# Vector-engine schedule: degree reciprocals computed between the two node passes, and the second pass's scale-and-add rewritten per chunk

A Trainium2 kernel in raw Bass, reviewed for correctness before it was run.

## The reference

~~~python
import numpy as np
import jax
import jax.numpy as jnp
def _softmax(x, axis=-1):
    return jax.nn.softmax(x, axis=axis)
def _gelu(x):
    return jax.nn.gelu(x, approximate=True)
def _silu(x):
    return jax.nn.silu(x)
def _sigmoid(x):
    return jax.nn.sigmoid(x)
def _layernorm(x, axis=-1, eps=1e-05):
    m = jnp.mean(x, axis=axis, keepdims=True)
    v = jnp.var(x, axis=axis, keepdims=True)
    return (x - m) / jnp.sqrt(v + eps)
def _scatter_add(tgt, idx, src, axis=0):
    return tgt.at[idx].add(src)
def _segment_sum(src, seg, n):
    return jax.ops.segment_sum(src, seg, n)
kernel_name = 'mk_gnn_preln_d2_gnn_r64_35de19'
def setup_inputs(seed: int=0):
    np.random.seed(seed)
    _w = jnp.asarray
    def _rec_inputs():
        import jax
        import jax.numpy as jnp
        _gk = jax.random.key(seed)
        x = -0.0003713 + 1 * jax.random.normal(jax.random.fold_in(_gk, 1), (50000, 128), jnp.float32)
        src = jax.random.randint(jax.random.fold_in(_gk, 2), (25000,), 0, 50000, jnp.int32)
        dst = jnp.minimum((50000 * jax.random.uniform(jax.random.fold_in(_gk, 3), (25000,)) ** 2.0).astype(jnp.int32), 49999)
        _o = jnp.argsort(dst, stable=True)
        src = src[_o]
        dst = dst[_o]
        edge_attr_128 = 5.93493e-05 + 1.00006 * jax.random.normal(jax.random.fold_in(_gk, 11), (25000, 128), jnp.float32)
        return (x, src, dst, edge_attr_128)
    x, src, dst, edge_attr_128 = _rec_inputs()
    def _L0_gnn_setup():
        import jax, jax.numpy as jnp
        import numpy as np
        N_NODES = 100000
        N_EDGES = 25000
        D_IN = 128
        D_OUT = 128
        key = jax.random.key(seed)
        k1, k2, k3, k4 = jax.random.split(key, 4)
        node_feature = jax.random.normal(k1, (N_NODES, D_IN), dtype=jnp.float32)
        scale = 1.0 / np.sqrt(D_IN)
        W_l = jax.random.normal(k2, (D_OUT, D_IN), dtype=jnp.float32) * scale
        W_r = jax.random.normal(k3, (D_OUT, D_IN), dtype=jnp.float32) * scale
        edge_index = jax.random.randint(k4, (2, N_EDGES), 0, N_NODES, dtype=jnp.int64)
        return {'node_feature': node_feature, 'W_l': W_l, 'W_r': W_r, 'edge_index': edge_index}
    _L0_gnn_all = _L0_gnn_setup()
    _L0_gnn_in = {k: v for k, v in _L0_gnn_all.items() if k in ('W_l', 'W_r')}
    del _L0_gnn_all
    def _L1_gnn_setup():
        import jax, jax.numpy as jnp
        import numpy as np
        N_NODES = 50000
        N_EDGES = 9375
        D = 128
        BN_EPS = 1e-05
        def _linear_init(key, fan_in, fan_out):
            kw, kb = jax.random.split(key)
            bound = 1.0 / np.sqrt(fan_in)
            W = jax.random.uniform(kw, (fan_in, fan_out), minval=-bound, maxval=bound, dtype=jnp.float32)
            b = jax.random.uniform(kb, (fan_out,), minval=-bound, maxval=bound, dtype=jnp.float32)
            return (W, b)
        def _bn(h, gamma, beta):
            mean = jnp.mean(h, axis=0)
            var = jnp.var(h, axis=0)
            return (h - mean) * jax.lax.rsqrt(var + BN_EPS) * gamma + beta
        key = jax.random.key(seed)
        ks = jax.random.split(key, 8)
        x = jax.random.normal(ks[0], (N_NODES, D), dtype=jnp.float32)
        edge_index = jax.random.randint(ks[1], (2, N_EDGES), 0, N_NODES, dtype=jnp.int32)
        edge_attr = jax.random.normal(ks[2], (N_EDGES, D), dtype=jnp.float32)
        W1, b1 = _linear_init(ks[3], 2 * D, D)
        W2, b2 = _linear_init(ks[4], D, D)
        W3, b3 = _linear_init(ks[5], D, D)
        g1 = jnp.ones((D,), jnp.float32)
        be1 = jnp.zeros((D,), jnp.float32)
        g2 = jnp.ones((D,), jnp.float32)
        be2 = jnp.zeros((D,), jnp.float32)
        return {'x': x, 'edge_index': edge_index, 'edge_attr': edge_attr, 'W1': W1, 'b1': b1, 'g1': g1, 'be1': be1, 'W2': W2, 'b2': b2, 'g2': g2, 'be2': be2, 'W3': W3, 'b3': b3}
    _L1_gnn_all = _L1_gnn_setup()
    _L1_gnn_in = {k: v for k, v in _L1_gnn_all.items() if k in ('W1', 'b1', 'g1', 'be1', 'W2', 'b2', 'g2', 'be2', 'W3', 'b3')}
    del _L1_gnn_all
    return {'x': x, 'src': src, 'dst': dst, 'edge_attr_128': edge_attr_128, 'L0_gnn_W_l': _L0_gnn_in['W_l'], 'L0_gnn_W_r': _L0_gnn_in['W_r'], 'L1_gnn_W1': _L1_gnn_in['W1'], 'L1_gnn_b1': _L1_gnn_in['b1'], 'L1_gnn_g1': _L1_gnn_in['g1'], 'L1_gnn_be1': _L1_gnn_in['be1'], 'L1_gnn_W2': _L1_gnn_in['W2'], 'L1_gnn_b2': _L1_gnn_in['b2'], 'L1_gnn_g2': _L1_gnn_in['g2'], 'L1_gnn_be2': _L1_gnn_in['be2'], 'L1_gnn_W3': _L1_gnn_in['W3'], 'L1_gnn_b3': _L1_gnn_in['b3']}
def reference(x, src, dst, edge_attr_128, L0_gnn_W_l, L0_gnn_W_r, L1_gnn_W1, L1_gnn_b1, L1_gnn_g1, L1_gnn_be1, L1_gnn_W2, L1_gnn_b2, L1_gnn_g2, L1_gnn_be2, L1_gnn_W3, L1_gnn_b3):
    import jax
    import jax.numpy as jnp
    def _L0_gnn_ref(node_feature, W_l, W_r, edge_index):
        import jax, jax.numpy as jnp
        import numpy as np
        N_NODES = 100000
        N_EDGES = 25000
        D_IN = 128
        D_OUT = 128
        src = edge_index[0]
        dst = edge_index[1]
        n = node_feature.shape[0]
        msg = node_feature[src]
        summed = jax.ops.segment_sum(msg, dst, num_segments=n)
        deg = jax.ops.segment_sum(jnp.ones((src.shape[0],), dtype=node_feature.dtype), dst, num_segments=n)
        agg = summed / jnp.maximum(deg, 1.0)[:, None]
        return agg @ W_l.T + node_feature @ W_r.T
    def _L1_gnn_ref(x, edge_index, edge_attr, W1, b1, g1, be1, W2, b2, g2, be2, W3, b3):
        import jax, jax.numpy as jnp
        import numpy as np
        N_NODES = 50000
        N_EDGES = 9375
        D = 128
        BN_EPS = 1e-05
        def _linear_init(key, fan_in, fan_out):
            kw, kb = jax.random.split(key)
            bound = 1.0 / np.sqrt(fan_in)
            W = jax.random.uniform(kw, (fan_in, fan_out), minval=-bound, maxval=bound, dtype=jnp.float32)
            b = jax.random.uniform(kb, (fan_out,), minval=-bound, maxval=bound, dtype=jnp.float32)
            return (W, b)
        def _bn(h, gamma, beta):
            mean = jnp.mean(h, axis=0)
            var = jnp.var(h, axis=0)
            return (h - mean) * jax.lax.rsqrt(var + BN_EPS) * gamma + beta
        src = edge_index[0]
        agg = jax.ops.segment_sum(edge_attr, src, num_segments=x.shape[0])
        h = jnp.concatenate([x, agg], axis=1)
        h = _bn(jax.nn.silu(h @ W1 + b1), g1, be1)
        h = _bn(jax.nn.silu(h @ W2 + b2), g2, be2)
        return h @ W3 + b3
    edge_index = jnp.stack([src, dst])
    h = jnp.maximum(_layernorm(x, axis=-1), 0.0)
    x = x + _L0_gnn_ref(h, L0_gnn_W_l, L0_gnn_W_r, edge_index)
    h = jnp.maximum(_layernorm(x, axis=-1), 0.0)
    x = x + _L1_gnn_ref(h, edge_index, edge_attr_128, L1_gnn_W1, L1_gnn_b1, L1_gnn_g1, L1_gnn_be1, L1_gnn_W2, L1_gnn_b2, L1_gnn_g2, L1_gnn_be2, L1_gnn_W3, L1_gnn_b3)
    return x
_drawn_inputs = setup_inputs
def setup_inputs(seed=0):
    import zlib
    import numpy as np
    out = dict(_drawn_inputs(seed))
    spreads = {'L1_gnn_g1': (1.0, 0.2),
     'L1_gnn_be1': (0.0, 0.8),
     'L1_gnn_g2': (1.0, 0.2),
     'L1_gnn_be2': (0.0, 0.1)}
    factors = {'L1_gnn_b1': 8.0, 'L1_gnn_b2': 7.475}
    for name, (base, spread) in spreads.items():
        noise = np.random.default_rng([zlib.crc32(name.encode()), seed]).standard_normal(out[name].shape)
        drawn = base * np.exp(spread * noise) if base else spread * noise
        out[name] = jnp.asarray(drawn.astype(out[name].dtype))
    for name, factor in factors.items():
        out[name] = (out[name] * factor).astype(out[name].dtype)
    return out
~~~

## The kernel before

This version passed the check below.

Parts that the change does not touch are left out, as marked.

~~~python
from contextlib import ExitStack
import concourse.bass as bass
from concourse import mybir
P = 128
ROWS = 4
GROUP = P * ROWS
CHUNKS = 2 * ROWS
ROUND = 2 * GROUP
def this(sem, par, i, inc=1):
    return sem[par], (i + 1) * inc
def two_ago(sem, par, i, inc=1):
    return sem[par], i * inc
def last(sem, par, i, inc=1):
    return sem[1 - par], (i + par) * inc
def gnn_layers(nc, x, src, dst, edge_attr, WlT, WrT, W1, b1, g1, be1, W2, b2, g2, be2, W3, b3, out):
    fp32 = mybir.dt.float32
    fp16 = mybir.dt.float16
    i32 = mybir.dt.int32
    u32 = mybir.dt.uint32
    ALU = mybir.AluOpType
    ACT = mybir.ActivationFunctionType
    N, D = x.shape
    E = src.shape[0]
    EPS = 1e-5
    POOL_H = 2
    ACT_A = 7
    RF = N // ROUND
    IT = RF // 2
    NODE_TAIL = [P, (N - RF * ROUND - GROUP) // ROWS]
    EDGE_TAIL = (E - RF * GROUP) // ROWS
    assert RF % 2 == 0 and E // GROUP == RF and GROUP + NODE_TAIL[1] * ROWS == N - RF * ROUND
    assert EDGE_TAIL * ROWS == E - RF * GROUP and 0 < EDGE_TAIL <= P and 0 < NODE_TAIL[1] <= P
    KEPT = 16
    KEPT_LATER = 21
    SPILLED = IT - KEPT
    assert 3 <= SPILLED <= KEPT < KEPT_LATER == IT - 3 and KEPT_LATER % 2 == 1
    FETCHED = 2 * (KEPT_LATER - KEPT)
    assert FETCHED == 1 + (KEPT_LATER - 3) // 2
    ACC_ROWS = 3 * P * -(-(N + GROUP) // (3 * P))
    ZPARTS = 12
    ZREP = 2
    ZCOLS = ACC_ROWS * D // P // RF // ZREP
    assert ZCOLS * RF * ZREP * P == ACC_ROWS * D and RF == 4 * ZPARTS
    COLS = (RF + 1) * CHUNKS
# ... lines 45 to 52 left out
    acc1 = nc.dram_tensor("acc1", (ACC_ROWS, D), fp32).ap()
    acc2 = nc.dram_tensor("acc2", (ACC_ROWS, D), fp32).ap()
    y_dram = nc.dram_tensor("y_dram", (N, D), fp32).ap()
    x1_dram = nc.dram_tensor("x1_dram", (N, D), fp32).ap()
    z_dram = nc.dram_tensor("z_dram", (RF - 2 * KEPT + 1, P, ROUND), fp32).ap()
    zz_dram = nc.dram_tensor("zz_dram", (RF - 2 * KEPT_LATER + 1, P, ROUND), fp32).ap()
    zy_dram = nc.dram_tensor("zy_dram", (RF - 2 * KEPT_LATER + 1, P, ROUND), fp32).ap()
# ... lines 60 to 71 left out
    with ctx:
        def sb(name, shape, dt=fp32):
            return ctx.enter_context(nc.sbuf_tensor(name, shape, dt))
        def sem(name):
            return ctx.enter_context(nc.semaphore(name))
# ... lines 77 to 89 left out
        src_tab = sb("src_tab", [P, RF + 1, 2, ROWS])
        rdeg = sb("rdeg", [P, COLS])
        xin = sb("xin", [P, 2, CHUNKS, D])
        zT = sb("zT", [P, 2 * KEPT_LATER, ROUND])
        zflat = zT[:, :, :].rearrange("p r c -> p (r c)")
        taken = [2 * KEPT * ROUND]
        def part(shape, dt=fp32):
            n = 1
# ... lines 98 to 108 left out
        order = part([P, ROWS, P])
        aux = part([P, 2, CHUNKS, D])
        table_ints = aux[:, :, :, :].rearrange("p a c d -> p (a c d)").bitcast(i32)
        IC = (RF + 1) * ROWS
        raw = table_ints[:, 0:2 * IC].rearrange("p (k c) -> p k c", k=2)
        ints = table_ints[:, 2 * IC:4 * IC].rearrange("p (k c) -> p k c", k=2)
        res = sb("res", [P, 2, CHUNKS, D])
        hT = sb("hT", [P, 2, CHUNKS, P])
        rows = part([P, 2, ROWS, D])
        hE = part([P, 2, ROWS, D])
# ... lines 119 to 139 left out
        ps = ctx.enter_context(nc.psum_tensor("ps", [P, 8, 512], fp32))
# ... lines 141 to 143 left out
        psV = ps[:, 5, :].rearrange("p (j c) -> p j c", c=P)
        psH = ps[:, 6, 0:COLS]
        psB = ps[:, 7, :]
        ps2 = [ps[:, 2 * k:2 * k + 2, :].rearrange("p b (j c) -> p (b j) c", c=P) for k in range(2)]
# ... lines 148 to 161 left out
        A = phase("a", common + " normed x_loaded icol_loaded h_ready")
        H = phase("h", "columns ready_p ready_c used")
        B = phase("b", common + " y_loaded a_loaded z_copied z_stored")
        C = phase("c", "transposed added silu stats stored")
        F = phase("f", "product silu stats stored")
        G = phase("g", "scaled product done stored")
# ... lines 168 to 177 left out
        block = ctx.enter_context(nc.Block())
        def pieces(tail):
            return [(slice(0, ROWS), NODE_TAIL[0]), (slice(ROWS, CHUNKS), NODE_TAIL[1])] if tail else \
                [(slice(0, CHUNKS), P)]
        def chunk_parts(tail):
            return [(c, NODE_TAIL[c // ROWS] if tail else P) for c in range(CHUNKS)]
        def edge_parts(tail):
            return EDGE_TAIL if tail else P
        def flat(t, par, c, p):
            return t[0:p, par, c, :].rearrange("p c d -> p (c d)")
        def rounds(eng, body, lo=0, hi=IT):
# ... lines 189 to 191 left out
            if hi > lo + 1:
                with eng.Fori(lo + 1, hi) as i:
                    for par in range(2):
                        body(i, par, False)
        def sweep(eng, body, bounds, wide=False):
            def fixed(r):
                return (r // 2, r % 2, r == RF, sum(b <= r // 2 for b in bounds)) if 0 <= r <= RF else None
            n = 4 if wide else 3
            def peeled(lo, hi):
# ... lines 201 to 223 left out
        def acc2_pair(i, odd):
            return xin if odd or (type(i) is int and i >= KEPT_LATER) else res
        def z_later(i, par):
            if type(i) is int and i >= KEPT_LATER:
                return (hT if i % 2 else res)[:, par, :, :]
            return kept(i, par)
        def x1_place(i, par):
            if type(i) is int and not 2 <= i < IT - 1:
                return (xin if i in (0, IT - 1) else res)[:, par, :, :]
            return kept(i - 2, par)
        def kept(i, par):
            return zT[:, 2 * i + par, :].rearrange("p (c q) -> p c q", q=P)
        def place_a(i, par, late):
            return (2 * (i - SPILLED) + par, kept(i - SPILLED, par)) if late else \
                (2 * (i + KEPT) + par, kept(i + KEPT - SPILLED, par))
        def round_a_of(i, par, tail, late):
            return RF if tail else place_a(i, par, late)[0]
        def rows_a(i, par, tail, late):
            return xin[:, par, :, :] if tail else place_a(i, par, late)[1]
        def spilled(d, t, tail):
            if not tail:
                return [(d, t.rearrange("p c q -> p (c q)"))]
            d = d.rearrange("f (c q) -> f c q", q=P)
            return [(d[:, c, 0:p], t[:, c, 0:p]) for c, p in pieces(True)]
        @block.sync
        def _(sp):
# ... lines 250 to 284 left out
            def store_a(i, par, tail, late):
                if not tail:
                    sp.dma_start(acc2_z[2 * i + par], zeros[:, :].unsqueeze(1).broadcast_to([P, ZREP, ZCOLS]))\
                        .then_inc(s_zero2, 16)
                if tail or not late:
                    sp.wait_ge(*this(A["added"], par, i))
                    store_nodes(res[:, par, :, :] if tail else rows_a(i, par, tail, late), y_v,
                                round_a_of(i, par, tail, late), tail, A["stored"][par])
                else:
# ... lines 294 to 302 left out
            def clear_acc1():
                sp.wait_ge(s_zeros, 1)
                for k in range(ZPARTS):
                    sp.dma_start(acc1_z[k], zeros[:, :].unsqueeze(1).broadcast_to([P, 4 * ZREP, ZCOLS]))\
                        .then_inc(s_zero1, 16)
            load_a(0, 0, False, False)
            load_a(0, 1, False, False)
            clear_acc1()
            sweep(sp, step_a, (SPILLED,), wide=True)
            store_a(IT, 0, True, True)
            def load_b_nodes(i, par, tail, spill):
                r = 2 * i + par
                sp.wait_ge(*two_ago(B["added"], par, i))
                load_nodes(aux[:, par, :, :], acc1_v, r, tail, B["a_loaded"][par])
                if spill:
                    load_nodes(xin[:, par, :, :], y_v, r, tail, B["y_loaded"][par])
            def load_b_edges(i, par, tail, spill):
                r = 2 * i + par
                src_i, ea = (src[RF * GROUP:E], ea_v[1]) if tail else (src_row[r], ea_v[0][r])
# ... lines 322 to 328 left out
            def step_b(before, now, after, ahead):
                i, par, tail, spill = now
                if ahead:
                    load_b_nodes(*ahead)
                sp.wait_ge(*this(B["added"], par, i))
                store_nodes(res[:, par, :, :], x1_v, 2 * i + par, tail, B["stored"][par])
                if ahead:
                    load_b_edges(*ahead)
            all_stored(A["stored"], KEPT)
            sp.wait_ge(*this(s_sc1, 0, IT, 64))
            sp.wait_ge(*this(s_sc1, 1, IT - 1, 64))
            sp.wait_ge(*this(A["transposed"], 0, IT))
            sp.wait_ge(*this(A["targets"], 0, IT))
            for par in range(2):
                load_b_nodes(0, par, False, 0)
                load_b_edges(0, par, False, 0)
            sweep(sp, step_b, (KEPT,), wide=True)
            sp.wait_ge(*this(s_sc2, 0, IT, 64))
            sp.wait_ge(*this(s_sc2, 1, IT - 1, 64))
            sp.wait_ge(*this(B["stored"], 1, IT - 1, 16))
            sp.wait_ge(B["stored"][0], 16 * (IT + 2))
            all_stored(B["z_stored"], KEPT)
            def load_c(i, odd, par, tail=False):
                load_nodes(acc2_pair(i, odd)[:, par, :, :], acc2_v, 2 * i + par, tail, acc2_loaded[odd][par])
# ... lines 353 to 363 left out
            def fetch(k):
                sp.dma_start(zT[:, 2 * KEPT + k, :], z_dram[k]).then_inc(s_fetched, 16)
            for i in range(2):
                for par in range(2):
                    load_c(i, i % 2, par)
            fetch(0)
            for par in range(2):
                load_late(z_dram, KEPT, KEPT_LATER, par, False, z_later(KEPT_LATER, par))
                reload_c(2, 1, 0, par)
            with sp.Fori(0, (KEPT_LATER - 3) // 2) as k:
# ... lines 374 to 380 left out
            for i, par, tail in late_rounds():
                nxt = i + 1 if (i, par) != (IT - 1, 1) else None
                if nxt and nxt <= IT and not (nxt == IT and par):
                    if i == KEPT_LATER:
                        sp.wait_ge(C["transposed"][par], i)
                    else:
                        sp.wait_ge(C["stored"][par], 16 * (i - KEPT_LATER))
                    load_late(z_dram, KEPT, nxt, par, nxt == IT, z_later(nxt, par))
                    sp.wait_ge(*this(C["transposed"], par, i))
                    load_c(nxt, nxt % 2, par, nxt == IT)
# ... lines 391 to 397 left out
            for par in range(2):
                load_x1(0, 0, par)
            before = None
            for i, par, tail in late_rounds():
                store_z(F, zy_dram, i, par, tail)
# ... lines 403 to 410 left out
            def store_out(i, par, tail=False):
                sp.wait_ge(*this(G["done"], par, i))
                store_nodes(x1_place(i, par), out_v, 2 * i + par, tail, G["stored"][par])
            def step_g(i, half, odd, par):
# ... lines 415 to 424 left out
            for i, par, tail in late_rounds():
                load_late(zy_dram, KEPT_LATER, i, par, tail, kept(i - KEPT_LATER, par))
            doubled(sp, step_g, 9, KEPT_LATER)
            for par in range(2):
# ... lines 429 to 438 left out
        def _(pool):
# ... lines 440 to 456 left out
            def gather(i, par, tail):
# ... lines 458 to 460 left out
                for j in range(ROWS):
                    pool.indirect_dma_start(
                        rows[0:p, par, j, :], None, x,
                        bass.IndirectOffsetOnAxis(ap=icol[0:p, par, j:j + 1], axis=0))\
                        .then_inc(A["rows_loaded"][par], 16)
            def scatter(ph, acc, s_sc, i, par, tail):
# ... lines 467 to 470 left out
                for j in range(ROWS):
                    pool.indirect_dma_start(
                        acc, bass.IndirectOffsetOnAxis(ap=target[0:p, par, j:j + 1], axis=0),
                        vrow[0:p, par, j, :], None, compute_op=ALU.add).then_inc(s_sc[par], 16)
            def histogram(i, par, tail):
                p = edge_parts(tail)
                hold(*two_ago(H["used"], par, i))
                hold(*this(H["columns"], par, i))
                for j in range(POOL_H):
                    ins = nc.gpsimd.tensor_scalar(hotp[0:p, par, j, :], iota_p[0:p, :], cols[0:p, par, 2, j:j + 1],
                                                  None, ALU.is_equal)
                ins.then_inc(H["ready_p"][par], 1)
            gather(0, 0, False)
# ... lines 484 to 503 left out
        def _(act):
# ... lines 505 to 512 left out
            def normalise(ph, t, to, i, par, tail, chunks):
                for c, p in chunk_parts(tail)[:chunks]:
                    k = ROWS + c
                    ins = nc.scalar.activation(to[0:p, c, :], t[0:p, c, :], ACT.Identity,
                                               bias=nm[0:p, par, k:k + 1], scale=rs[0:p, par, k:k + 1])
                ins.then_inc(ph["act_normed"][par], 1)
            def relu(ph, i, par, tail):
                act.wait_ge(*this(ph["transposed"], par, i))
                act.wait_ge(*two_ago(ph["product"], par, i))
                for c, p in pieces(tail):
                    ins = nc.scalar.activation(hT[:, par, c, 0:p], psR[:, c, 0:p], ACT.Relu)
                ins.then_inc(ph["relu"][par], 1)
# ... lines 525 to 535 left out
            def body_a(before, now, after):
# ... lines 537 to 544 left out
                act.wait_ge(*two_ago(A["transposed"], par, i))
                normalise(A, rows_a(i, par, tail, late), aux[:, par, :, :], i, par, tail, ACT_A)
                copy_sums(A, i, par, tail)
                relu(A, i, par, tail)
                copy_v(A, s_sc1, i, par, tail)
                root(A, after)
            root(A, (0, 0))
            sweep(act, body_a, (SPILLED,))
            def copy_z(i, par, tail, spill):
                act.wait_ge(*this(B["product"], par, i))
                for c, p in pieces(tail):
                    z = hT[:, par, c, 0:p] if spill else kept(i, par)[:, c, 0:p]
                    ins = nc.scalar.activation(z, psQ[:, c, 0:p], ACT.Copy)
                ins.then_inc(B["z_copied"][par], 1)
                if spill:
                    act.wait_ge(*this(B["z_copied"], par, i))
                    for d, t in spilled(z_dram[2 * (i - KEPT) + par], hT[:, par, :, :], tail):
                        act.dma_start(d, t).then_inc(B["z_stored"][par], 16)
            def body_b(before, now, after):
                i, par, tail, spill = now
                act.wait_ge(*this(B["nm_ready"], par, i))
                act.wait_ge(*last(B["transposed"], par, i))
                normalise(B, res[:, par, :, :], normed_b, i, par, tail, CHUNKS)
                if before:
                    copy_z(*before)
                copy_sums(B, i, par, tail)
                if spill:
                    act.wait_ge(B["z_stored"][par], (i - KEPT) * 16)
                relu(B, i, par, tail)
                root(B, after)
                copy_v(B, s_sc2, i, par, tail)
            act.wait_ge(s_w, 16 * 13)
            root(B, (0, 0))
            sweep(act, body_b, (KEPT,))
            copy_z(IT, 0, True, 1)
            def silu_c(i, par, tail):
                act.wait_ge(*this(C["added"], par, i))
                for c, p in pieces(tail):
                    t = z_later(i, par)[:, c, 0:p]
                    ins = nc.scalar.activation(t, t, ACT.Silu, bias=vecs[:, 0:1])
# ... lines 585 to 595 left out
            def silu_f(i, par, tail):
                act.wait_ge(*this(F["product"], par, i))
                for c, p in pieces(tail):
                    ins = nc.scalar.activation(z_later(i, par)[:, c, 0:p], ps2[par][:, c, 0:p], ACT.Silu,
                                               bias=bn[:, 0, 7:8])
# ... lines 601 to 604 left out
            bn_root(1)
            act.wait_ge(s_bn[1], 6)
            act.wait_ge(F["stored"][0], 16 * (IT - KEPT_LATER + 2))
            act.wait_ge(F["stored"][1], 16 * (IT - KEPT_LATER))
            def scale_g(i, par, tail):
                is_late = type(i) is int and i >= KEPT_LATER
                if is_late:
                    act.wait_ge(*late(i, par, tail, 3))
                act.wait_ge(*two_ago(G["product"], par, i))
                z = kept(i - KEPT_LATER if is_late else i, par)
                for c, p in pieces(tail):
                    ins = nc.scalar.activation(hT[:, par, c, 0:p], z[:, c, 0:p], ACT.Identity,
                                               bias=bn[:, 1, 6:7], scale=bn[:, 1, 4:5])
                ins.then_inc(G["scaled"][par], 1)
            rounds(act, scale_g, 0, KEPT_LATER)
            for r in late_rounds():
                scale_g(*r)
        @block.vector
        def _(dve):
            done = [0]
            def link(ins):
                done[0] += 1
                ins.then_inc(s_chain, 1)
                dve.wait_ge(s_chain, done[0])
            nc.vector.memset(eps[:, :], EPS).then_inc(s_eps, 1)
            nc.vector.memset(zeros[:, :], 0.0).then_inc(s_zeros, 1)
            nc.vector.memset(hots, 0.0).then_inc(s_z0, 1)
            link(nc.vector.memset(mv[:, :, :, :], 1.0))
            dve.wait_ge(s_z0, 2)
            dve.wait_ge(s_idx, 64)
            dve.wait_ge(s_const, 5)
            for k, tab in enumerate((dst_tab, src_tab)):
                r3 = raw[:, k, :].rearrange("p (r j) -> p r j", j=ROWS)
                link(nc.vector.tensor_copy(tab[:, :, 0, :], r3))
                for j in range(ROWS):
                    ins = nc.vector.tensor_scalar(tab[:, :, 1, j], tab[:, :, 0, j], -1.0, dump[:, j:j + 1],
                                                  ALU.mult, ALU.add)
                link(ins)
            link(nc.vector.tensor_scalar(ints[:, 0, :], raw[:, 0, :], 2, P - 1, ALU.logical_shift_right,
                                         ALU.bitwise_and))
            nc.vector.tensor_copy(dst_tab[:, :, 2, :], ints[:, 0, :].rearrange("p (r j) -> p r j", j=ROWS))
            link(nc.vector.tensor_scalar(ints[:, 1, :], raw[:, 0, :], 9, None, ALU.logical_shift_right))
            link(nc.vector.tensor_scalar(ints[:, 0, :], raw[:, 0, :], ROWS - 1, None, ALU.bitwise_and))
            link(nc.vector.scalar_tensor_tensor(
                dst_tab[:, :, 3, :], ints[:, 1, :].rearrange("p (r j) -> p r j", j=ROWS), float(ROWS),
                ints[:, 0, :].rearrange("p (r j) -> p r j", j=ROWS), ALU.mult, ALU.add))
            chain = {"at": 0, "n": 0}
            def link_(ins):
                chain["n"] += 1
                ins.then_inc(s_chain, 1)
                dve.wait_ge(s_chain, chain["at"] + chain["n"])
            def compare(ph, i, par, tail):
                p = edge_parts(tail)
                dve.wait_ge(*this(ph["mv_ready"], par, i))
                dve.wait_ge(*this(ph["row_loaded"], par, i, 16))
                dve.wait_ge(*two_ago(ph["summed"], par, i))
                row = irow[0:p, par, 0:p * ROWS].rearrange("p (q j) -> p j q", j=ROWS)
                for j in range(ROWS):
                    at = j * (j + 1) // 2
                    ins = nc.vector.scalar_tensor_tensor(
                        same[0:p, par, at:at + j + 1, 0:p], row[:, 0:j + 1, :], cols[0:p, par, 0, j:j + 1],
                        order[0:p, ROWS - 1 - j:ROWS, 0:p], ALU.is_equal, ALU.mult,
                        accum_out=count[0:p, par, j:j + 1])
                link_(ins)
                dve.wait_ge(*two_ago(s_sc1 if ph is A else s_sc2, par, i, 64))
                link_(nc.vector.scalar_tensor_tensor(shift[0:p, par, :], count[0:p, par, :], 1.5,
                                                     cols[0:p, par, 1, :], ALU.is_gt, ALU.mult))
                nc.vector.tensor_tensor(target[0:p, par, :], shift[0:p, par, :], cols[0:p, par, 0, :], ALU.add)\
                    .then_inc(ph["targets"][par], 1)
            def chained(body, per):
                def run(before, now, after):
                    chain["at"] = done[0] + (2 * now[0] + now[1]) * per
                    chain["n"] = 0
                    body(before, now, after)
                    assert chain["n"] == per, chain["n"]
                return run
            def histogram(i, par, tail):
                p = edge_parts(tail)
                dve.wait_ge(*two_ago(H["used"], par, i))
                nc.vector.tensor_copy(cols[:, par, :, :], dst_tab[:, 2 * i + par, :, :]).then_inc(H["columns"][par], 1)
                dve.wait_ge(*this(H["columns"], par, i))
                for j in range(POOL_H, ROWS):
                    nc.vector.tensor_scalar(hotp[0:p, par, j, :], iota_p[0:p, :], cols[0:p, par, 2, j:j + 1], None,
                                            ALU.is_equal)
                for j in range(ROWS):
                    ins = nc.vector.tensor_scalar(hotc[0:p, par, j, :], iota_c[0:p, :], cols[0:p, par, 3, j:j + 1],
                                                  None, ALU.is_equal)
                ins.then_inc(H["ready_c"][par], 1)
            rounds(dve, histogram)
            histogram(IT, 0, True)
            dve.wait_ge(*this(H["used"], 0, IT))
            link(nc.vector.tensor_scalar(rdeg[:, :], psH, 1.0, None, ALU.max))
            link(nc.vector.reciprocal(rdeg[:, :], rdeg[:, :]))
            def scales(ph, i, par):
                dve.wait_ge(*this(ph["sd_ready"], par, i))
                link_(nc.vector.reciprocal(rs[:, par, :], sd[:, par, :]))
                link_(nc.vector.scalar_tensor_tensor(nm[:, par, :], mv[:, par, :, 0], -1.0, rs[:, par, :],
                                                     ALU.mult, ALU.mult))
                dve.sem_inc(ph["nm_ready"][par], 1)
            def add_a(i, par, tail, late):
                dve.wait_ge(*this(A["product"], par, i))
                x_t = rows_a(i, par, tail, late)
                y_t = res[:, par, :, :] if tail else x_t
                for c, q in pieces(tail):
                    ins = nc.vector.tensor_tensor(y_t[0:q, c, :], psQ[0:q, c, :], x_t[0:q, c, :], ALU.add)
                ins.then_inc(A["added"][par], 1)
            def body_a(before, now, after):
                i, par, tail, late = now
                p = edge_parts(tail)
                dve.wait_ge(*((A["x_loaded"][0], 16 * (IT + 2)) if tail else this(A["x_loaded"], par, i, 16)))
                x_t = rows_a(i, par, tail, late)
                for c, q in chunk_parts(tail):
                    nc.vector.bn_stats(st6[0:q, par, ROWS + c, :], x_t[0:q, c, :])
                dve.wait_ge(*this(A["rows_loaded"], par, i, 64))
                for j in range(ROWS):
                    ins = nc.vector.bn_stats(st6[0:p, par, j, :], rows[0:p, par, j, :])
                link_(ins)
                nc.vector.tensor_copy(cols[:, par, :, :], dst_tab[:, round_a_of(i, par, tail, late), :, :])
                for c, q in chunk_parts(tail):
                    nc.vector.bn_aggr(mv[0:q, par, ROWS + c, :], st6[0:q, par, ROWS + c, :])
                for j in range(ROWS):
                    ins = nc.vector.bn_aggr(mv[0:p, par, j, :], st6[0:p, par, j, :])
                ins.then_inc(A["mv_ready"][par], 1)
                compare(A, i, par, tail)
                dve.wait_ge(*two_ago(A["h_ready"], par, i))
                dve.wait_ge(*two_ago(A["act_normed"], par, i))
                scales(A, i, par)
                dve.wait_ge(*two_ago(A["transposed"], par, i))
                for c, q in chunk_parts(tail)[ACT_A:]:
                    k = ROWS + c
                    ins = nc.vector.tensor_scalar(aux[0:q, par, c, :], x_t[0:q, c, :], mv[0:q, par, k, 0:1],
                                                  rs[0:q, par, k:k + 1], ALU.subtract, ALU.mult)
                ins.then_inc(A["normed"][par], 1)
                if before:
                    add_a(*before)
            sweep(dve, chained(body_a, 5), (SPILLED,))
            add_a(IT, 0, True, True)
            done[0] += (RF + 1) * 5
            def body_b(before, now, after):
                i, par, tail, spill = now
                r = 2 * i + par
                if spill:
                    dve.wait_ge(B["y_loaded"][par], (i - KEPT + 1) * 16 + (16 if tail else 0))
                dve.wait_ge(*((B["a_loaded"][0], 16 * (IT + 2)) if tail else this(B["a_loaded"], par, i, 16)))
                dve.wait_ge(*two_ago(B["stored"], par, i, 16))
                dve.wait_ge(*two_ago(B["act_normed"], par, i))
                for c, q in pieces(tail):
                    n = c.stop - c.start
                    deg = rdeg[0:q, bass.ds(r * CHUNKS + c.start, n)].unsqueeze(2).broadcast_to([q, n, D])
                    ins = nc.vector.tensor_tensor(res[0:q, par, c, :], aux[0:q, par, c, :], deg, ALU.mult)
                link_(ins)
                for c, q in pieces(tail):
                    y = xin[0:q, par, c, :] if spill else kept(i, par)[0:q, c, :]
                    ins = nc.vector.tensor_tensor(res[0:q, par, c, :], res[0:q, par, c, :], y, ALU.add)
                ins.then_inc(B["added"][par], 1)
                dve.wait_ge(*this(B["added"], par, i))
                for c, q in chunk_parts(tail):
                    ins = nc.vector.bn_stats(st6[0:q, par, ROWS + c, :], res[0:q, par, c, :])
                link_(ins)
                nc.vector.tensor_copy(cols[:, par, 0:2, :], src_tab[:, r, :, :])
                for c, q in chunk_parts(tail):
                    ins = nc.vector.bn_aggr(mv[0:q, par, ROWS + c, :], st6[0:q, par, ROWS + c, :])
                ins.then_inc(B["mv_ready"][par], 1)
                compare(B, i, par, tail)
                scales(B, i, par)
            sweep(dve, chained(body_b, 6), (KEPT,))
            done[0] += (RF + 1) * 6
            def count_batch(ph, i, par, tail, stretch):
                dve.wait_ge(*this(ph["silu"], par, i))
                for n in range(2):
                    p = NODE_TAIL[n] if tail else P
                    c = slice(n * ROWS, (n + 1) * ROWS)
                    ins = nc.vector.bn_stats(bst[:, bass.ds((2 * i + par) * 2 + n, 1), :].rearrange("p a s -> p (a s)"),
                                             z_later(i, par)[:, c, 0:p])
                ins.then_inc(ph["stats"][par], 1)
            def body_c(before, now, after):
                i, par, tail, stretch = now
                dve.wait_ge(*this(C["transposed"], par, i))
                if stretch == 1:
                    dve.wait_ge(s_fetched, 16 * (2 * (i - KEPT) + par + 1))
                if stretch == 2:
                    dve.wait_ge(*late(i, par, tail, 1))
                for c, p in pieces(tail):
                    t = z_later(i, par)[:, c, 0:p]
                    ins = nc.vector.tensor_tensor(t, ps2[par][:, c, 0:p], t, ALU.add)
                ins.then_inc(C["added"][par], 1)
                if before:
                    count_batch(C, *before)
            sweep(dve, body_c, (KEPT, KEPT_LATER))
            count_batch(C, IT, 0, True, 2)
            def fold(k, sems):
                dve.wait_ge(*this(sems, 1, IT - 1))
                dve.wait_ge(*this(sems, 0, IT))
                nc.vector.bn_aggr(bn[:, k, 0:2], bst[:, :, :].rearrange("p a s -> p (a s)")).then_inc(s_bn[k], 1)
                dve.wait_ge(s_bn[k], 2)
                nc.vector.reciprocal(bn[:, k, 3:4], bn[:, k, 2:3]).then_inc(s_bn[k], 1)
                dve.wait_ge(s_bn[k], 3)
                nc.vector.tensor_tensor(bn[:, k, 4:5], bn[:, k, 3:4], vecs[:, 3 * k + 1:3 * k + 2], ALU.mult)\
                    .then_inc(s_bn[k], 1)
                dve.wait_ge(s_bn[k], 4)
                nc.vector.tensor_tensor(bn[:, k, 5:6], bn[:, k, 4:5], bn[:, k, 0:1], ALU.mult).then_inc(s_bn[k], 1)
                dve.wait_ge(s_bn[k], 5)
                nc.vector.tensor_tensor(bn[:, k, 6:7], vecs[:, 3 * k + 2:3 * k + 3], bn[:, k, 5:6], ALU.subtract)\
                    .then_inc(s_bn[k], 1)
            dve.wait_ge(s_w, 16 * 13)
            fold(0, C["stats"])
            nc.vector.tensor_scalar(w2s[:, :], w2[:, :], bn[:, 0, 4:5], None, ALU.mult).then_inc(s_bn[0], 1)
            dve.wait_ge(s_bw, 1)
            nc.vector.tensor_tensor(bn[:, 0, 7:8], psB[:, 0:1], vecs[:, 3:4], ALU.add).then_inc(s_bn[0], 1)
            def body_f(before, now, after):
                count_batch(F, *now)
            sweep(dve, body_f, (KEPT_LATER,))
            fold(1, F["stats"])
            def finish(i, half, odd, par, tail=False):
                dve.wait_ge(x1_loaded[odd][par], 16 * (half + (2 if tail else 1)))
                chain["at"], chain["n"] = done[0] + 2 * i + par, 0
                t = x1_place(i, par)
                for c, q in pieces(tail):
                    b3c = b3b[0:q, :].unsqueeze(1).broadcast_to([q, c.stop - c.start, D])
                    ins = nc.vector.tensor_tensor(t[0:q, c, :], t[0:q, c, :], b3c, ALU.add)
                link_(ins)
                dve.wait_ge(*this(G["product"], par, i))
                for c, q in pieces(tail):
                    ins = nc.vector.tensor_tensor(t[0:q, c, :], t[0:q, c, :], ps2[par][0:q, c, :], ALU.add)
                ins.then_inc(G["done"][par], 1)
            for i in range(3):
                for par in range(2):
                    finish(i, i // 2, i % 2, par)
            doubled(dve, finish, 3, IT - 1)
            for i, par, tail in late_rounds()[4:]:
                finish(i, i // 2, i % 2, par, tail)
        @block.tensor
        def _(pe):
            pe.wait_ge(s_const, 5)
            pe.wait_ge(s_w, 16 * 13)
            pe.wait_ge(s_z0, 1)
            nc.tensor.matmul(psH, hotp[:, 0, 0, :], hotc[:, 0, 0, :], start=True, stop=False).then_inc(s_z0, 1)
            def count_edges(i, par, tail):
                p = edge_parts(tail)
                pe.wait_ge(*this(H["ready_p"], par, i))
                pe.wait_ge(*this(H["ready_c"], par, i))
                for j in range(ROWS):
                    ins = nc.tensor.matmul(psH, hotp[0:p, par, j, :], hotc[0:p, par, j, :], start=False,
                                           stop=bool(tail and j == ROWS - 1))
                ins.then_inc(H["used"][par], 1)
            rounds(pe, count_edges)
            count_edges(IT, 0, True)
            def transposes(t, ps_t, tail):
                for c, p in chunk_parts(tail):
                    ins = nc.tensor.transpose(ps_t[:, c, 0:p], t[0:p, c, :], ident[0:p, 0:p])
                return ins
            def presum(t, par, tail):
                p = edge_parts(tail)
                for j in reversed(range(ROWS)):
                    at = j * (j + 1) // 2
                    ins = nc.tensor.matmul(psA[:, 0:j + 1, 0:p], t[0:p, par, j, :], same[0:p, par, at:at + j + 1, 0:p],
                                           start=(j == ROWS - 1), stop=(j == 0))
# ... lines 862 to 867 left out
            def round_a(i, par, tail):
# ... lines 869 to 874 left out
                pe.wait_ge(*last(A["relu"], par, i))
                transposes(aux[:, par, :, :], psR, tail).then_inc(A["transposed"][par], 1)
                pe.wait_ge(*this(A["sum_copied"], par, i))
                pe.wait_ge(*last(A["v_copied"], par, i))
                edge_product(wl, par, tail).then_inc(A["v_ready"][par], 1)
                pe.wait_ge(*this(A["relu"], par, i))
                pe.wait_ge(*last(A["added"], par, i))
                for c, q in chunk_parts(tail):
                    ins = nc.tensor.matmul(psQ[0:q, c, :], hT[:, par, c, 0:q], wr[:, :], start=True, stop=True)
                ins.then_inc(A["product"][par], 1)
# ... lines 885 to 933 left out
            def round_g(i, par, tail):
                pe.wait_ge(*this(G["scaled"], par, i))
                pe.wait_ge(*two_ago(G["done"], par, i))
                for c, q in chunk_parts(tail):
                    ins = nc.tensor.matmul(ps2[par][0:q, c, :], hT[:, par, c, 0:q], w3[:, :], start=True, stop=True)
                ins.then_inc(G["product"][par], 1)
# ... lines 940 to 943 left out
_ARGS = ["x", "src", "dst", "edge_attr_128", "L0_gnn_W_l", "L0_gnn_W_r", "L1_gnn_W1", "L1_gnn_b1", "L1_gnn_g1",
         "L1_gnn_be1", "L1_gnn_W2", "L1_gnn_b2", "L1_gnn_g2", "L1_gnn_be2", "L1_gnn_W3", "L1_gnn_b3"]
def kernel(**inputs):
# ... lines 947 to 952 left out
    for name in _ARGS:
# ... lines 954 to 958 left out
        args.append(nc.dram_tensor(f"in_{name}_dram", a.shape, _mybir.dt.from_np(a.dtype), kind="ExternalInput").ap())
    shape = tuple(inputs["x"].shape)
    args.append(nc.dram_tensor("out_0_dram", shape, _mybir.dt.float32, kind="ExternalOutput").ap())
# ... lines 962 to 965 left out
~~~

## The change

The Vector engine no longer stops between the degree histogram and phase A. The evacuation of `psH` and its reciprocal into `rdeg` move to just before phase B, the first phase that reads `rdeg`. In phase B, the multiply by the reciprocal degree and the addition of `y` become one `scalar_tensor_tensor` per 128-column chunk, with the degree as a per-partition scalar. This removes a full pass over `res` and one self-wait, so the chained count per round falls from six to five.

~~~diff
--- before.py
+++ after.py
@@ -691,11 +691,8 @@
                                                   None, ALU.is_equal)
                 ins.then_inc(H["ready_c"][par], 1)
             rounds(dve, histogram)
             histogram(IT, 0, True)
-            dve.wait_ge(*this(H["used"], 0, IT))
-            link(nc.vector.tensor_scalar(rdeg[:, :], psH, 1.0, None, ALU.max))
-            link(nc.vector.reciprocal(rdeg[:, :], rdeg[:, :]))
             def scales(ph, i, par):
                 dve.wait_ge(*this(ph["sd_ready"], par, i))
                 link_(nc.vector.reciprocal(rs[:, par, :], sd[:, par, :]))
                 link_(nc.vector.scalar_tensor_tensor(nm[:, par, :], mv[:, par, :, 0], -1.0, rs[:, par, :],
@@ -739,24 +736,24 @@
                     add_a(*before)
             sweep(dve, chained(body_a, 5), (SPILLED,))
             add_a(IT, 0, True, True)
             done[0] += (RF + 1) * 5
+            dve.wait_ge(*this(H["used"], 0, IT))
+            link(nc.vector.tensor_scalar(rdeg[:, :], psH, 1.0, None, ALU.max))
+            link(nc.vector.reciprocal(rdeg[:, :], rdeg[:, :]))
             def body_b(before, now, after):
                 i, par, tail, spill = now
                 r = 2 * i + par
                 if spill:
                     dve.wait_ge(B["y_loaded"][par], (i - KEPT + 1) * 16 + (16 if tail else 0))
                 dve.wait_ge(*((B["a_loaded"][0], 16 * (IT + 2)) if tail else this(B["a_loaded"], par, i, 16)))
                 dve.wait_ge(*two_ago(B["stored"], par, i, 16))
                 dve.wait_ge(*two_ago(B["act_normed"], par, i))
-                for c, q in pieces(tail):
-                    n = c.stop - c.start
-                    deg = rdeg[0:q, bass.ds(r * CHUNKS + c.start, n)].unsqueeze(2).broadcast_to([q, n, D])
-                    ins = nc.vector.tensor_tensor(res[0:q, par, c, :], aux[0:q, par, c, :], deg, ALU.mult)
-                link_(ins)
-                for c, q in pieces(tail):
-                    y = xin[0:q, par, c, :] if spill else kept(i, par)[0:q, c, :]
-                    ins = nc.vector.tensor_tensor(res[0:q, par, c, :], res[0:q, par, c, :], y, ALU.add)
+                y = xin[:, par, :, :] if spill else kept(i, par)
+                for c, q in chunk_parts(tail):
+                    deg = rdeg[0:q, bass.ds(r * CHUNKS + c, 1)]
+                    ins = nc.vector.scalar_tensor_tensor(res[0:q, par, c, :], aux[0:q, par, c, :], deg, y[0:q, c, :],
+                                                         ALU.mult, ALU.add)
                 ins.then_inc(B["added"][par], 1)
                 dve.wait_ge(*this(B["added"], par, i))
                 for c, q in chunk_parts(tail):
                     ins = nc.vector.bn_stats(st6[0:q, par, ROWS + c, :], res[0:q, par, c, :])
@@ -766,10 +763,10 @@
                     ins = nc.vector.bn_aggr(mv[0:q, par, ROWS + c, :], st6[0:q, par, ROWS + c, :])
                 ins.then_inc(B["mv_ready"][par], 1)
                 compare(B, i, par, tail)
                 scales(B, i, par)
-            sweep(dve, chained(body_b, 6), (KEPT,))
-            done[0] += (RF + 1) * 6
+            sweep(dve, chained(body_b, 5), (KEPT,))
+            done[0] += (RF + 1) * 5
             def count_batch(ph, i, par, tail, stretch):
                 dve.wait_ge(*this(ph["silu"], par, i))
                 for n in range(2):
                     p = NODE_TAIL[n] if tail else P
~~~

## The check

The check is the build for the chip, then a run in the instruction-level simulator with its race detector on. The run must end, and the outputs must be finite and agree with the reference within bounds. The ways it can end:

A. it passes
B. a data race: two accesses to the same memory (SBUF, PSUM or DRAM) that nothing orders, a PSUM bank conflict among them
C. a semaphore race: a wait that different increments can meet, or an increment or clear that is not ordered with a wait and can change what the wait sees
D. deadlock or hang: instructions wait on each other for ever, whether the build finds the cycle, the simulator stops, or the run times out
E. NaN or inf turns up in an output or on the way
F. wrong values: finite, but they differ from the reference by more than the check allows
G. a read of memory that was never written or still holds another tile's data, or an access out of bounds
H. the build refuses the kernel: no space, an operand or instruction that the hardware rules do not allow, or a check of the builder such as low-precision accumulation
I. the chip stops the program with an error

## The review, before the run

**Histogram handover to phase A (least trusted).** The deleted early `dve.wait_ge(*this(H["used"], 0, IT))` guarded more than `psH`. PE increments `H["used"]` only after waiting on `H["ready_p"]`, which Pool increments after its two compares. So that wait also ordered DVE's phase A after Pool's last reads of `cols`.

With N=50000, RF is 48, IT is 24 and the tail round uses par 0. In `histogram(IT, 0, True)`:
- DVE writes `cols[:, 0]` and signals `H["columns"]`.
- Pool then reads `cols[0:p, par, 2, j:j + 1]` for j = 0, 1 on 106 partitions.

DVE next enters `body_a` for (0, 0) and executes `nc.vector.tensor_copy(cols[:, par, :, :], dst_tab[:, round_a_of(...), :, :])`. This overwrites the same `cols[:, 0, 2, 0:2]`. The waits between the two are:
- `A["x_loaded"]`: signalled by loads that SP issues, with no dependence on Pool's histogram.
- `A["rows_loaded"][0]` at 64: signalled by `gather(0, 0, False)`. That call stands directly after the definition of Pool's `histogram`, so it precedes every Pool histogram call. Its completion says nothing about the tail compare.
- `link_`: DVE's own `s_chain` only.
- `two_ago(H["used"], 0, IT)` inside the tail histogram: value 24, which covers par-0 rounds 0 to 23 and not the tail.

No semaphore path leads from Pool's tail read to DVE's new write. The Trainium skill ("Trainium Architecture — The Big Picture") says engines synchronise only through semaphores. Between the two accesses DVE runs six compares and twelve `bn_stats`, so Pool probably finishes first and the values come out right. A detector that works on ordering would still report a write against an unordered read. Par 1 is exposed in the same way if `gather(0, 1)` is also issued early.

PE's tail matmul also reads `hotp` and `hotc` with no DVE wait before phase A. Whether `hots` shares bytes with a phase A buffer is in lines not shown.

**psH and rdeg.** Bank 6 must now survive phase A. The visible views use bank 5 (`psV`), bank 7 (`psB`) and banks 0 to 3 (`ps2`); nothing visible uses bank 6. COLS is 49·8 = 392, which fits one bank. The moved wait still precedes the read, and both `link` calls order `rdeg` before `body_b`. `rdeg` is its own `sb` tensor. Safe.

**s_chain counts.** `body_a` has 1 + 2 + 2 = 5 links. `body_b` loses the multiply's link and also has 5. `chained(body_b, 5)` and `done[0] += (RF + 1) * 5` agree. The two moved links come after the phase A total is added, so their targets are right. `finish` starts from the updated `done[0]`. Safe.

**Fused operation.** The operand order matches the use in `compare`: (aux · deg) + y. `chunk_parts(tail)` gives 128 partitions for chunks 0–3 and 84 for 4–7, matching `pieces`. Column `r * CHUNKS + c` is the column that the old broadcast read. Arithmetic stays fp32. `res` reuse is still covered by `B["stored"]` and `B["act_normed"]`, and `B["added"]` is raised by the last chunk, with DVE waiting on it before `bn_stats`.

**Build risk.** `rdeg[0:q, bass.ds(r * CHUNKS + c, 1)]` is a pointer scalar at a loop-dependent address. Every other visible pointer scalar is static, and `cols` itself is a static staging copy of table rows. A refusal is possible, though no shown rule forbids this form.

**Deadlock.** PE's histogram does not depend on phase A, so the later wait is always met.

The fix is to keep the `H["used"]` wait before phase A's first `cols` write. Only the evacuation needs to move.

Chances: A 20%, B 56%, C 3%, D 2%, E 1%, F 3%, G 2%, H 12%, I 1%.

Forecast: B.

## The result

The version failed with a data race.

~~~text
RaceCondition: Single-core race (core 0)
WRITE(zT) without proper synchronization with prior op READ(zT) which is Pool instruction #118, but this WRITE is only synchronized with Pool instructions through #115.
Prior Instruction I-1273 :  PL TensorScalarPtr out=[dt.float16@zT_set+74752:[[86016, 106], [1, 128]]] in=[dt.float16@iota_p_set:[[128, 106], [1, 128]], dt.float32@zT_set+42700:[[43008, 106], [1, 1]]] op0=AluOpType.is_equal reverse0=False op1=AluOpType.bypass reverse1=False apply_transpose=False is_tensor_scalar_addr=False is_scalar_tensor_tensor=False is_tensor_tensor_scan=False negate_second_output=False 
Current Instruction I-3004 : DVE TensorCopy wait:S[vector_chain]>=10 out=[dt.float32@zT_set+42692:[[43008, 128], [1, 16]]] in=[dt.float32@dst_tab_set+512:[[784, 128], [1, 16]]] 
Prior Instruction Traceback:
  File
~~~

## The repair

A later version passed the same check. Against the failing version:

~~~diff
--- before.py
+++ after.py
@@ -686,18 +686,19 @@
                 for j in range(POOL_H, ROWS):
                     nc.vector.tensor_scalar(hotp[0:p, par, j, :], iota_p[0:p, :], cols[0:p, par, 2, j:j + 1], None,
                                             ALU.is_equal)
                 for j in range(ROWS):
                     ins = nc.vector.tensor_scalar(hotc[0:p, par, j, :], iota_c[0:p, :], cols[0:p, par, 3, j:j + 1],
                                                   None, ALU.is_equal)
                 ins.then_inc(H["ready_c"][par], 1)
             rounds(dve, histogram)
             histogram(IT, 0, True)
+            dve.wait_ge(*this(H["used"], 0, IT))
             def scales(ph, i, par):
                 dve.wait_ge(*this(ph["sd_ready"], par, i))
                 link_(nc.vector.reciprocal(rs[:, par, :], sd[:, par, :]))
                 link_(nc.vector.scalar_tensor_tensor(nm[:, par, :], mv[:, par, :, 0], -1.0, rs[:, par, :],
                                                      ALU.mult, ALU.mult))
                 dve.sem_inc(ph["nm_ready"][par], 1)
             def add_a(i, par, tail, late):
                 dve.wait_ge(*this(A["product"], par, i))
                 x_t = rows_a(i, par, tail, late)
@@ -731,19 +732,18 @@
                     k = ROWS + c
                     ins = nc.vector.tensor_scalar(aux[0:q, par, c, :], x_t[0:q, c, :], mv[0:q, par, k, 0:1],
                                                   rs[0:q, par, k:k + 1], ALU.subtract, ALU.mult)
                 ins.then_inc(A["normed"][par], 1)
                 if before:
                     add_a(*before)
             sweep(dve, chained(body_a, 5), (SPILLED,))
             add_a(IT, 0, True, True)
             done[0] += (RF + 1) * 5
-            dve.wait_ge(*this(H["used"], 0, IT))
             link(nc.vector.tensor_scalar(rdeg[:, :], psH, 1.0, None, ALU.max))
             link(nc.vector.reciprocal(rdeg[:, :], rdeg[:, :]))
             def body_b(before, now, after):
                 i, par, tail, spill = now
                 r = 2 * i + par
                 if spill:
                     dve.wait_ge(B["y_loaded"][par], (i - KEPT + 1) * 16 + (16 if tail else 0))
                 dve.wait_ge(*((B["a_loaded"][0], 16 * (IT + 2)) if tail else this(B["a_loaded"], par, i, 16)))
                 dve.wait_ge(*two_ago(B["stored"], par, i, 16))
~~~

## Which parts matter

Each of these was run through the same check:

- only the part of the repair at lines 695 to 695 (from `def scales(ph, i, par):`) of the failing version: passed the check
- only the part of the repair at lines 740 to 740 (from `dve.wait_ge(*this(H["used"], 0, IT))`) of the failing version: failed with a data race, as before

## Why

**The shared bytes.** `cols` is a small staging table that DVE fills for each round. It is used by the degree histogram and again by phase A. Pool reads it in the histogram:

`ins = nc.gpsimd.tensor_scalar(hotp[0:p, par, j, :], iota_p[0:p, :], cols[0:p, par, 2, j:j + 1],`

DVE rewrites it in `body_a`:

`nc.vector.tensor_copy(cols[:, par, :, :], dst_tab[:, round_a_of(i, par, tail, late), :, :])`

**What the tool names.** The message can be matched to these two lines by its numbers.

- The prior read covers 106 partitions. EDGE_TAIL is (25000 − 48·512)/4 = 106, so this is a compare of the tail histogram, which uses par 0.
- The write starts at `zT_set+42692` and covers 16 elements, four rows of four. The read is at 42700, eight elements in, which is `cols[0:p, 0, 2, 0:1]`, so j = 0.
- The write's source is `dst_tab_set+512`. One round of `dst_tab` is 16 elements, so this is round 32. `place_a(0, 0, False)` gives 2·(0 + 16) + 0 = 32, which is phase A's round (0, 0).
- The write waits on the vector chain at 10. Nine `link` calls run before phase A: one for the memset, two for each of the two tables, and four for the index arithmetic. The first `link_` of `body_a(0, 0)` raises the chain to 10.

**Why nothing orders them.** Before the change DVE waited on `dve.wait_ge(*this(H["used"], 0, IT))` ahead of phase A. PE raises `H["used"]` for the tail only after waiting on `H["ready_p"]`, and Pool raises that on its last tail compare. The wait therefore covered Pool's reads as well as `psH`.

The change moved the wait below phase A along with the evacuation. DVE's strongest remaining knowledge of Pool is then `two_ago(H["used"], par, i)` in the tail histogram, with value 24. That covers par 0 up to round 46 only. With two Pool compares per round, 116 and 117 would be round 47's and 118 the tail's first. This fits "only synchronized with Pool instructions through #115", though the numbering of Pool instructions is not shown in full.

**The repair.** The added line puts the wait back after `histogram(IT, 0, True)` and before phase A. `H["used"][0]` reaching 25 implies that both tail compares are done. Pool and PE take the rounds in order, so it implies the same for round 47's reads of par 1. This is a real ordering between the two accesses; it does not merely quiet the checker.

The run with only this addition passed, so it is sufficient for this check. Deleting the later wait alone failed as before. That deletion is tidying: DVE has already met the same threshold on the same semaphore, and the full repair, without the later wait, passed.

The moved `tensor_scalar` and `reciprocal` on `rdeg`, the fused `scalar_tensor_tensor`, and the chain count of five stay in the repaired version, which passed. They have nothing to do with the fault.

**What is not settled.** The tool's message names one race. Whether round 47's par 1 read, or PE's tail reads of `hotp` and `hotc`, would also have been reported is not shown. A narrower wait on `H["ready_p"]` is not run.

## On a chip

The order is truly missing: the Trainium skill ("Trainium Architecture — The Big Picture") says engines synchronise only through semaphores. If DVE's copy landed first, Pool would build the tail edges' one-hot rows from round 32's columns, and some degrees could be wrong. By the code, DVE has six compares and twelve `bn_stats` to run first, so Pool probably wins; no chip run is shown.

## The review in hindsight

The review forecast the right class and named the exact pair: Pool's tail read of `cols[:, 0, 2, 0:2]` against the `tensor_copy` of `body_a` (0, 0). The deciding step was asking what the deleted wait had guarded: "The deleted early `dve.wait_ge(*this(H["used"], 0, IT))` guarded more than `psH`." It then listed the waits that DVE still meets before the write, apart from DVE's own `H["columns"]`, and showed that none comes from Pool's tail compares. The value 24 that it worked out for `two_ago` fits the tool's statement that the write is ordered only up to an earlier Pool instruction.

Its suggested repair, keeping the `H["used"]` wait before phase A and moving only the evacuation, is the one that passed.

One suspicion turned out empty. The loop-dependent pointer scalar `rdeg[0:q, bass.ds(r * CHUNKS + c, 1)]` was the one build risk named beside the 12% given to a build refusal, although the review itself found no rule against it. The passing version keeps that line, so the build accepts it.

## What to carry to other kernels

When a wait is moved or deleted, list every access that it ordered, including those reached through another engine's chain, and not only the operand on the next line. Here a wait that seemed to belong to a PSUM read also protected a staging table that Pool was still reading. For a small buffer shared by two phases, find the last reader on every engine and name the semaphore that holds back the next phase's first write. Move the computation if that helps, check that it is still ordered after its own producers, and leave the wait ahead of the first write that reuses the buffer.
